# A change to a kernel

A Trainium2 kernel in raw Bass. Each change is traced through the code before it is run; then its result is given, and at the end why.

## The inputs

From the reference program:

~~~python
kernel_name = 'mk_perceiver_d1_seqx_r4_e643f4'
~~~

The reference program's inputs, by name, type and shape:

~~~text
x: float32 [32, 64, 256]
ctx_1024: float32 [32, 1601, 256]
_lenS2: int32 [32]
L0_xattn_Wk: float32 [256, 256]
L0_xattn_bk: float32 [256]
L0_xattn_Wq: float32 [256, 256]
L0_xattn_bq: float32 [256]
L0_xattn_Wv: float32 [256, 256]
L0_xattn_bv: float32 [256]
L0_attn_W_w: float32 [768, 256]
L0_attn_W_b: float32 [768]
L0_attn_proj_w: float32 [256, 256]
L0_attn_proj_b: float32 [256]
L0_attn_ln_g: float32 [256]
L0_attn_ln_b: float32 [256]
L0_attn_rpb: float32 [1023, 16]
L0_ffn_w_gate: float32 [768, 256]
L0_ffn_w_up: float32 [768, 256]
L0_ffn_w_down: float32 [256, 768]
~~~

## The kernel

This version passes the check below. Parts that the changes do not touch are left out, as marked.

~~~python
from contextlib import ExitStack
import numpy as np
import concourse.bass as bass
from concourse import mybir
ALU = mybir.AluOpType
ACT = mybir.ActivationFunctionType
AX = mybir.AxisListType
F32 = mybir.dt.float32
F16 = mybir.dt.float16
I32 = mybir.dt.int32
P = 128
B, SQ, D, H = 32, 64, 256, 16
DH = D // H
LK = 1601
KT = D // P
ROWS = B * SQ
TILES = ROWS // P
PAIRS = H // 2
NT = -(-LK // P)
LAST = LK - (NT - 1) * P
CH = 512
HALF = 2 * CH
NCH = -(-LK // CH)
W_SCALE = 256.0
MASK = 32768.0
ROW_M, ROW_MASK, KROWS = 96, 104, 105
Q_SCALE = 0.25 / W_SCALE
LN_EPS = 1e-5
ROUND = 12582912.0
VW = DH + 1
def chunk(c):
    return c * CH, min((c + 1) * CH, LK)
C_ID, C_HM, C_DM, C_IQ, C_HQ = 0, 128, 130, 138, 202
C_ALL = C_HQ + 2
# ... lines 35 to 45 left out
SCHEDULE = [
# ... lines 47 to 62 left out
UNITS = [x for x in SCHEDULE if x[0] in ("K", "V", "MX", "MT", "OT")]
PER = {k: sum(x[0] == k for x in SCHEDULE) for k in ("K", "V", "MX", "MT", "OT", "ST", "PV", "CH", "QS")}
RING = 3
OSTEPS = 5
A_MX = 16
def k_part(i):
    if i < 6:
        return slice(i % 2, i % 2 + 1), *chunk(i // 2)
    return slice(0, KT), *chunk(3)
def k_written(n, i):
    return (PER["K"] + 1) * n + (i + 1 if i < 6 else 8)
def mx_part(i):
    if i < A_MX:
        return i // 4, [(i // 4 + 4 * (i % 4 // 2), 0)], i % 2
# ... lines 77 to 84 stand in the diff
    dve.wait_ge(step, first + 2)
    dve.tensor_tensor(t, t, ve, ALU.mult).then_inc(step, 1)
    dve.wait_ge(step, first + 3)
    dve.tensor_scalar(t, t, -0.5, 1.5, ALU.mult, ALU.add).then_inc(step, 1)
    dve.wait_ge(step, first + 4)
    dve.tensor_tensor(r, r, t, ALU.mult).then_inc(step, 1)
    dve.wait_ge(step, first + 5)
def cross_attention(nc, sb, ctx, dram):
    def alloc(name, shape, dt):
        return ctx.enter_context(nc.sbuf_tensor(name, shape, dt))
    def psum(name, shape):
        return ctx.enter_context(nc.psum_tensor(name, shape, F32))
    def sem(name):
        return ctx.enter_context(nc.semaphore(name))
# ... lines 99 to 104 stand in the diff
    WV_HI = alloc("WV_HI", [P, KT, D], F16)
    WV_LO = alloc("WV_LO", [P, KT, D], F16)
    BQ = alloc("BQ", [P, KT], F32)
    BK = alloc("BK", [P, KT], F32)
    BV = alloc("BV", [P, D], F32)
    LENI = alloc("LENI", [P, B], I32)
    LEN = alloc("LEN", [P, B], F32)
    LENP = alloc("LENP", [B, 1], F32)
    LENPI = alloc("LENPI", [B, 1], I32)
# ... lines 114 to 119 left out
    STK_MEM = [alloc(f"STK{u}", [P, PAIRS * LK], F16) for u in range(2)]
    STK = [mem[:, :].rearrange("p (j t) -> p j t", j=PAIRS) for mem in STK_MEM]
    V = [alloc(f"V{u}", [P, NT, H, VW], F32) for u in range(2)]
    PR = alloc("PR", [P, 2, H * SQ], F32)
    QSTK = alloc("QSTK", [P, PAIRS, ROWS], F16)
    QS = alloc("QS", [P, 2, PAIRS, 2, SQ], F16)
    MXP = alloc("MXP", [P, PAIRS, NCH], F32)
    MCOL = alloc("MCOL", [P, P], F32)
# ... lines 128 to 131 left out
    O_PS = psum("O_PS", [P, 512])
    W_PS = [psum(f"W_PS{i}", [P, 512]) for i in range(RING)]
    V1 = V[1][:, :, :, :].rearrange("p t h v -> p (t h v)")
    TOKI = V1[0:B, 0:LK]
    KMH = V1[0:B, LK + 1:2 * LK + 1].bitcast(F16)[:, 0:LK]
    QMR = V1[32:33, 0:ROWS // 2].bitcast(F16)
# ... lines 138 to 157 stand in the diff
    stk_a = [sem(f"stk_a{c}") for c in range(4)]
    stk_b = [sem(f"stk_b{c}") for c in range(4)]
    v_ps, v_sb = sem("v_ps"), sem("v_sb")
    qs_ready = sem("qs_ready")
# ... lines 162 to 185 stand in the diff
                break
        if kind == "K":
            need(eng, k_32, k_written(at + 2, i))
        elif kind == "V":
            need(eng, v_sb, PER["V"] * (at + 1) + i + 1)
        elif kind == "MX":
            need(eng, mx_done, PER["MX"] * (at + 1) + i + 1)
        elif kind == "MT":
# ... lines 194 to 220 stand in the diff
        def load(n):
            need(sp, ctx_lo, 2 * n)
            for k in range(KT):
                sp.dma_start(CTX[:, k, :], dram["ctx_t"][bass.ds(n, 1), k * P:(k + 1) * P, :].rearrange("a p t -> p (a t)"))\
                    .then_inc(in_ctx, 16)
        def stack(n, u, half):
            lo, hi = (0, HALF) if half == 0 else (HALF, LK)
            done = stk_a if half == 0 else stk_b
            if half == 0:
                need(sp, s_ps, NT * (n - 1))
            sp.wait_ge(k_lo, PER["K"] * n + (4 if half == 0 else 7))
            if half == 0:
                sp.dma_start(STK[u][ROW_MASK:ROW_MASK + 1, :, :],
                             dram["kmask"][bass.ds(n, 1), :].rearrange("a (o t) -> a o t", o=1).broadcast_to([1, PAIRS, LK]))\
                    .then_inc(stk_m, 16)
            for c in range(4):
                rows = slice(32 * c, 32 * c + 32)
                for q, part in enumerate((K_HI, K_LO, K_HI)):
                    sp.dma_start(STK[u][32 * q:32 * q + 32, c::4, lo:hi], part[rows, :, lo:hi]).then_inc(done[c], 16)
        def query_stack(lo, hi, done):
            for c in range(4):
# ... lines 242 to 281 stand in the diff
            k32 = K32[:, i % 4, 0:size].rearrange("p (m t) -> p m t", t=hi - lo)
            pool.wait_ge(k_32, k_written(n, i))
            if i == 0:
                for c in range(4):
                    need(pool, stk_a[c], 48 * n)
            elif i == 4:
                for c in range(4):
                    need(pool, stk_b[c], 48 * n)
            zero = MCOL[:, 0:1].unsqueeze(2).broadcast_to([P, m.stop - m.start, hi - lo])
            pool.tensor_tensor(K_HI[:, m, lo:hi], k32, zero, ALU.add).then_inc(k_hi, 1)
            pool.wait_ge(k_hi, PER["K"] * n + i + 1)
            pool.tensor_tensor(K_LO[:, m, lo:hi], k32, K_HI[:, m, lo:hi], ALU.subtract).then_inc(k_lo, 1)
        def ctx_low(n, u, half):
            lo, hi = (0, HALF) if half == 0 else (HALF, LK)
# ... lines 296 to 328 stand in the diff
                    free_bank(pe, b, pos)
                    bank = W_PS[pos % RING]
                if kind == "ST":
                    par = (u + i) % 2
                    if i == 0:
                        pe.wait_ge(m_rows, b + 1)
                    need(pe, p_sb, NT * b + i - 1)
                    m = P if i < NT - 1 else LAST
                    for j in range(PAIRS):
                        last = pe.matmul(S_PS[par][0:m, j * 2 * SQ:(j + 1) * 2 * SQ],
                                         STK[u][0:KROWS, j, i * P:i * P + m], QS[0:KROWS, u, j, :, :],
                                         start=True, stop=True)
                    last.then_inc(s_ps, 1)
                elif kind == "PV":
                    par = (u + i) % 2
                    m = P if i < NT - 1 else LAST
# ... lines 345 to 350 stand in the diff
                        last = pe.matmul(O_PS[r:r + VW, (h // 4) * SQ:(h // 4 + 1) * SQ],
                                         V[u][0:m, i, h, :], PR[0:m, par, h * SQ:(h + 1) * SQ],
                                         start=(i == 0 and h < 4), stop=(i == NT - 1), skip_group_check=True)
                    last.then_inc(pv_done, 1)
                elif kind == "K":
                    n = b + 2
                    ms, lo, hi = k_part(i)
# ... lines 358 to 364 left out
                elif kind == "V":
                    for s in range(2 if i < 6 else 1):
                        t = 2 * i + s
                        lo, hi = t * P, min((t + 1) * P, LK)
# ... lines 369 to 371 left out
                                             start=(e == 0), stop=(e == 5), skip_group_check=True)
                    last.then_inc(v_ps, 1)
                elif kind == "MX":
                    n = b + 1
                    c, todo, at = mx_part(i)
                    lo, hi = chunk(at)
# ... lines 378 to 385 stand in the diff
                        pe.wait_ge(stk_b[c], 48 * (n + 1))
                    for j, s in todo:
                        last = pe.matmul(bank[:, s * LAST:s * LAST + hi - lo], QS[0:KROWS, w, j, :, :],
                                         STK[w][0:KROWS, j, lo:hi], start=True, stop=True, skip_group_check=True)
                    last.then_inc(mx_ps, 1)
                elif kind == "MT":
                    pe.wait_ge(m_col, b + 2)
                    pe.transpose(bank[:, 0:P], MCOL[:, :], CST[:, C_ID:C_ID + P]).then_inc(m_ps, 1)
# ... lines 394 to 398 left out
        def turn(r):
            for t in range(4 * r, 4 * r + 4):
                pe.wait_ge(xn_ready, t + 1)
                if t % 2 == 0 and t >= 4:
                    pe.wait_ge(xt_lo, t // 2 - 1)
                for k in range(KT):
                    last = pe.transpose(XT_BANK[t // 2 % 2][:, (2 * k + t % 2) * P:(2 * k + t % 2 + 1) * P],
                                        XN[:, t % 4, k * P:(k + 1) * P], CST[:, C_ID:C_ID + P])
                last.then_inc(xt_ps, 1)
# ... lines 408 to 435 stand in the diff
            last = pe.transpose(W_PS[0][0:SQ, g4 * P:(g4 + 1) * P], OSB[:, g4, :], CST[:, C_ID:C_ID + P])
# ... lines 437 to 460 stand in the diff
                    m = P if i < NT - 1 else LAST
                    act.wait_ge(s_ps, NT * b + i + 1)
                    need(act, pv_done, NT * b + i - 1)
                    nc.scalar.activation(PR[0:m, par, :], S_PS[par][0:m, :], ACT.Exp).then_inc(p_sb, 1)
                elif kind == "K":
                    n = b + 2
                    ms, lo, hi = k_part(i)
                    act.wait_ge(k_ps, PER["K"] * n + i + 1)
                    need(act, k_lo, PER["K"] * n + i - 3)
                    for s, m in enumerate(range(ms.start, ms.stop)):
                        cols = slice(s * LAST, s * LAST + hi - lo)
                        nc.scalar.activation(K32[:, i % 4, cols], bank[:, cols], ACT.Identity,
                                             bias=BK[:, m:m + 1], scale=1 / W_SCALE).then_inc(k_32, 1)
                elif kind == "V":
                    n = b + 1
                    act.wait_ge(v_ps, PER["V"] * n + i + 1)
                    need(act, pv_done, NT * (n - 1))
                    t0, t1, m = (2 * i, 2 * i + 2, P) if i < 6 else (12, 13, LAST)
# ... lines 479 to 518 stand in the diff
            need(dve, v_ps, PER["V"] * (n - 1))
            dve.tensor_copy(CTX_HI[:, u, :, lo:hi], CTX[:, :, lo:hi]).then_inc(ctx_hi, 1)
        def query_stack(n, w):
            need(dve, s_ps, NT * (n - 1))
            for a in range(2):
                dve.tensor_scalar(QS[0:KROWS, w, :, a, :], QSTK[0:KROWS, :, bass.ds(n * SQ, SQ)],
                                  CST[0:KROWS, C_HQ + a:C_HQ + a + 1], None, ALU.mult).then_inc(qs_ready, 1)
        def part_max(n, i, bank):
            dve.wait_ge(mx_ps, PER["MX"] * n + i + 1)
            if i == 0:
                need(dve, m_col, n)
            if i < 24:
                _, todo, at = mx_part(i)
                j = todo[0][0]
                dve.tensor_reduce(MXP[:, j, at:at + 1], bank[:, :], AX.X, ALU.max).then_inc(mx_done, 1)
            else:
                g4 = 4 * (i - 24)
                dve.tensor_reduce(MXP[:, g4:g4 + 4, 3], bank[:, 0:4 * LAST].rearrange("p (j t) -> p j t", j=4),
                                  AX.X, ALU.max).then_inc(mx_done, 1)
            if i == PER["MX"] - 1:
                dve.wait_ge(mx_done, PER["MX"] * (n + 1))
                need(dve, m_ps, n)
                dve.tensor_reduce(MCOL[:, ROW_M:ROW_M + PAIRS], MXP[:, :, :], AX.X, ALU.max).then_inc(m_col, 1)
        def max_rows(n, w, bank):
            dve.wait_ge(m_ps, n + 1)
            rows = slice(ROW_M, ROW_M + PAIRS)
            dve.tensor_tensor(QS[rows, w].rearrange("p j a q -> p j (a q)"),
# ... lines 546 to 557 stand in the diff
            dve.tensor_tensor(OTMP[rows], heads[:, :, 0:DH], RDEN[rows, :].unsqueeze(2).broadcast_to([SQ, H, DH]),
                              ALU.mult).then_inc(o_step, 1)
            dve.wait_ge(o_step, o + 2)
# ... lines 561 to 574 stand in the diff
                elif kind == "MX":
                    part_max(n, i, bank)
# ... lines 577 to 591 stand in the diff
                dve.tensor_tensor(XT_LO[:, :, cols], XT_BANK[v % 2].rearrange("p (k r) -> p k r", k=KT),
# ... lines 593 to 652 stand in the diff
def self_attention(nc, sb, ctx, dram):
    def alloc(name, shape, dt):
        return ctx.enter_context(nc.sbuf_tensor(name, shape, dt))
    def psum(name, shape):
        return ctx.enter_context(nc.psum_tensor(name, shape, F32))
    def sem(name):
        return ctx.enter_context(nc.semaphore(name))
    X, CST, STAT = sb["X"], sb["CST"], sb["STAT"]
    XN = alloc("XN2", [P, TILES, D], F32)
    XHI = alloc("XHI", [P, KT, ROWS], F16)
    XLO = alloc("XLO", [P, KT, ROWS], F16)
    MV = alloc("MV2", [P, TILES, 2], F32)
    VE, SD, RS, VT = (alloc(s, [P, TILES], F32) for s in ("VE2", "SD2", "RS2", "VT2"))
# ... lines 666 to 668 left out
    BQK = alloc("BQK", [P, 4], F32)
# ... lines 670 to 676 left out
    V = alloc("V2", [P, TILES, D], F32)
# ... lines 678 to 681 left out
    T = alloc("T", [P, 2, PAIRS, 2, SQ], F32)
    MX = alloc("MX2", [P, 2, PAIRS, 2], F32)
    SM = alloc("SM2", [P, 2, PAIRS, 2], F32)
    PT = XHI[:, :, :].rearrange("p k r -> p (k r)").bitcast(F32).rearrange("p (u j r) -> p u j r", u=2, j=PAIRS)
    OT = XLO[:, 0, :].bitcast(F32).rearrange("p (u g r) -> p u g r", u=2, g=4)
    S_PS = [psum(f"S2_PS{i}", [P, 1024]) for i in range(2)]
    T_PS = psum("T2_PS", [P, 1024])
    O_PS = psum("O2_PS", [P, 512])
# ... lines 690 to 694 left out
    sm = {s: sem(s) for s in names}
# ... lines 696 to 698 left out
    def _(sp):
        sp.dma_start(WRAW[:, :, :], dram["w_t"].rearrange("(k p) n -> p k n", p=P)).then_inc(sm["in_w2"], 16)
        sp.dma_start(BQK[:, :], dram["bqk"]).then_inc(sm["in_small"], 16)
        for tile, name in ((BV, "bv2"), (BP, "bp"), (LG, "ln_g"), (LB, "ln_b")):
            sp.dma_start(tile[:, :], dram[name].rearrange("(a d) -> a d", a=1).broadcast_to([P, D])).then_inc(sm["in_small"], 16)
# ... lines 704 to 726 left out
    def need(eng, s, value):
        if isinstance(value, int) and value <= 0:
            return
        eng.wait_ge(s, value)
    @block.tensor
    def _(pe):
# ... lines 733 to 741 left out
        for i in range(16):
            m, lo = qk_unit(i)
# ... lines 744 to 751 left out
        for v in range(TILES // 2):
# ... lines 753 to 756 left out
            for s in range(2):
                lo = (2 * v + s) * P
# ... lines 759 to 768 left out
        def body(s, u):
# ... lines 770 to 808 left out
    def _(act):
# ... lines 810 to 816 left out
        for i in range(16):
            m, lo = qk_unit(i)
            act.wait_ge(sm["qk_ps"], i + 1)
            nc.scalar.activation(QK_HI[:, m, lo:lo + CH], RINGS[2 + i % 2], ACT.Identity,
                                 bias=BQK[:, m:m + 1], scale=1 / W_SCALE).then_inc(sm["qk_hi"], 1)
        act.wait_ge(sm["v2_sb"], TILES // 2)
        act.wait_ge(sm["zeroed"], 2)
        def body(s, u):
            if live(s, 2):
                t = s - 2
                act.wait_ge(sm["p2_ps"], t + 1)
                need(act, sm["pv2"], t - 1)
                nc.scalar.activation(PT[:, u, :, :], T_PS[:, :].rearrange("p (j r) -> p j r", j=PAIRS), ACT.Copy)\
                    .then_inc(sm["pt_sb"], 1)
            if live(s, 2):
                t = s - 2
                act.wait_ge(sm["pv2"], t + 1)
                need(act, sm["y_ps"], t - 1)
                nc.scalar.activation(OT[:, u, :, :], O_PS[:, :].rearrange("p (g r) -> p g r", g=4), ACT.Copy)\
                    .then_inc(sm["ot_sb"], 1)
            if live(s, 1):
                t = s - 1
                need(act, sm["pv2"], t - 1)
                for w in range(2):
                    rows = slice(64 * w, 64 * w + 64)
                    nc.scalar.activation(VS[rows, 1 - u, w, :], V[rows, bass.ds(t, 1), :].rearrange("p a d -> p (a d)"), ACT.Copy)\
                        .then_inc(sm["vs"], 1)
            if live(s, 0):
                act.wait_ge(sm["t_sub"], s + 1)
                nc.scalar.activation(T[:, u], T[:, u], ACT.Exp).then_inc(sm["t_exp"], 1)
# ... lines 847 to 854 left out
    def _(pool):
# ... lines 856 to 861 left out
        for i in range(16):
            m, lo = qk_unit(i)
# ... lines 864 to 869 left out
        def body(s, u):
            if live(s, 1):
                t = s - 1
                pool.wait_ge(sm["t_sum"], 2 * t + 2)
                pool.tensor_tensor(T[:, 1 - u], T[:, 1 - u], SM[:, 1 - u].unsqueeze(3).broadcast_to([P, PAIRS, 2, SQ]),
                                   ALU.mult).then_inc(sm["t_norm"], 1)
            if live(s, 0):
                pool.wait_ge(sm["t_max"], s + 1)
                pool.tensor_tensor(T[:, u], T[:, u], MX[:, u].unsqueeze(3).broadcast_to([P, PAIRS, 2, SQ]),
                                   ALU.subtract).then_inc(sm["t_sub"], 1)
# ... lines 880 to 886 left out
    def _(dve):
# ... lines 888 to 897 left out
        for v in range(TILES // 2):
            cols = slice(2 * v * P, (2 * v + 2) * P)
# ... lines 900 to 928 left out
        def body(s, u):
            if live(s, 1):
                t = s - 1
                dve.wait_ge(sm["t_exp"], t + 1)
                need(dve, sm["t_norm"], t - 1)
                dve.tensor_reduce(SM[:, 1 - u], T[:, 1 - u], AX.X, ALU.add).then_inc(sm["t_sum"], 1)
                dve.wait_ge(sm["t_sum"], 2 * t + 1)
                dve.reciprocal(SM[:, 1 - u], SM[:, 1 - u]).then_inc(sm["t_sum"], 1)
            if live(s, 0):
                dve.wait_ge(sm["s2_ps"], s + 1)
                need(dve, sm["p2_ps"], s - 1)
                for w in range(2):
                    dve.scalar_tensor_tensor(T[:, u, :, w, :],
                                             S_PS[u][:, :].rearrange("p (j w k) -> p j w k", j=PAIRS, w=2)[:, :, w, :],
                                             1 / 16, BIAS[:, :, :], ALU.mult, ALU.add).then_inc(sm["t_a"], 1)
                dve.wait_ge(sm["t_a"], 2 * s + 2)
                need(dve, sm["t_sub"], s - 1)
                dve.tensor_reduce(MX[:, u], T[:, u], AX.X, ALU.max).then_inc(sm["t_max"], 1)
            if live(s, -1):
                queries(s + 1, 1 - u)
            if live(s, 3):
                t = s - 3
                dve.wait_ge(sm["y_ps"], t + 1)
                y = XN[:, bass.ds(t, 1), :].rearrange("p a d -> p (a d)")
                dve.tensor_tensor(y, Y_PS[:, 0:D], y, ALU.add).then_inc(sm["y_sb"], 1)
                dve.wait_ge(sm["y_sb"], t + 1)
                dve.bn_stats(STAT[:, bass.ds(t, 1), :].rearrange("p a s -> p (a s)"), y).then_inc(sm["y_stat"], 1)
# ... lines 956 to 974 left out
def feed_forward(nc, sb, ctx, dram):
    def alloc(name, shape, dt):
        return ctx.enter_context(nc.sbuf_tensor(name, shape, dt))
    def psum(name, shape):
        return ctx.enter_context(nc.psum_tensor(name, shape, F32))
    X, CST = sb["X"], sb["CST"]
    NBLK = INNER * D // P // WBLOCK
    XN = alloc("XN3", [P, TILES, D], F32)
    XT_HI, XT_LO = alloc("XT3_HI", [P, KT, ROWS], F16), alloc("XT3_LO", [P, KT, ROWS], F16)
    MV = alloc("MV3", [P, TILES, 2], F32)
    VE, SD, RS, VT = (alloc(s, [P, TILES], F32) for s in ("VE3", "SD3", "RS3", "VT3"))
# ... lines 986 to 1003 left out
    W_PS = [psum(f"W3_PS{i}", [P, 512]) for i in range(6)]
# ... lines 1005 to 1054 left out
            pool.tensor_tensor(blk, blk, wide(WI), ALU.mult).then_inc(sm["w_step"], 1)
            pool.wait_ge(sm["w_step"], n + 1)
            pool.tensor_scalar(blk, blk, ROUND, ROUND, ALU.add, ALU.subtract).then_inc(sm["w_step"], 1)
            pool.wait_ge(sm["w_step"], n + 2)
            pool.tensor_scalar(blk, blk, -W_MAX - 1, W_MAX, ALU.max, ALU.min).then_inc(sm["w_step"], 1)
            pool.wait_ge(sm["w_step"], n + 3)
            pool.tensor_tensor(blk, blk, wide(WS), ALU.mult).then_inc(sm["w_step"], 1)
# ... lines 1062 to 1200 left out
        for lo, hi in OUT_COLS:
# ... lines 1202 to 1244 left out
            dve.tensor_copy(A1[0:1, col], A1[0:1, col]).then_inc(sm["scale"], 1)
        scales(0)
        for t in range(TILES):
            dve.tensor_scalar(XN[:, t, :], XN[:, t, :], INV[:, 0:1], ROUND, ALU.mult, ALU.add).then_inc(sm["xr"], 1)
# ... lines 1249 to 1330 left out
        for c, (lo, hi) in enumerate(OUT_COLS):
# ... lines 1332 to 1342 left out
def program(nc, out, **dram):
    with ExitStack() as top:
        kmask = nc.dram_tensor("kmask", (B, LK), F16).ap()
        sb = {"X": top.enter_context(nc.sbuf_tensor("X", [P, TILES, D], F32)),
              "CST": top.enter_context(nc.sbuf_tensor("CST", [P, C_ALL], F32)),
              "STAT": top.enter_context(nc.sbuf_tensor("STAT", [P, TILES, 6], F32))}
        dram = dict(dram, kmask=kmask, out=out)
# ... lines 1350 to 1356 left out
    rows = np.zeros((4, 32, 4, D), w.dtype)
# ... lines 1358 to 1360 left out
    index = np.arange(SQ)[None, :] - np.arange(SQ)[:, None] + SQ - 1
# ... lines 1362 to 1369 left out
        wq_t=c(np.asarray(inp["L0_xattn_Wq"]).T), bq=c(np.asarray(inp["L0_xattn_bq"]).reshape(KT, P).T),
# ... lines 1371 to 1376 left out
        cst=constants(), tok=np.arange(LK, dtype=np.float32).reshape(1, LK))
# ... lines 1378 to 1390 left out
~~~

## The check

Each version is built for the chip and then run in the instruction-level simulator with its race detector on. The run must end, and the outputs must be finite and agree with the reference within bounds. A version can fail by a data race, a semaphore race, a deadlock, NaN or inf, wrong values, a read of memory that it has not written, or a refusal by the build. The simulator fills memory that was never written with NaN and refuses most reads of bytes that still belong to an earlier tile.

## Change 1, to the kernel above

~~~diff
--- before.py
+++ after.py
@@ -77,8 +77,8 @@
     if i < 24:
         return i % 8 // 2, [(i % 8 // 2 + 4 * (i % 2), 0)], 2
     return None, [(4 * (i - 24) + s, s) for s in range(4)], 3
-def inverse_deviation(dve, ve, sd, r, t, step, sqrt_ready, first):
-    dve.wait_ge(sqrt_ready, 1)
+def inverse_deviation(dve, ve, sd, r, t, step, sqrt_ready, roots, first):
+    dve.wait_ge(sqrt_ready, roots)
     dve.reciprocal(r, sd).then_inc(step, 1)
     dve.wait_ge(step, first + 1)
     dve.tensor_tensor(t, r, r, ALU.mult).then_inc(step, 1)
@@ -99,6 +99,7 @@
     X, CST, STAT = sb["X"], sb["CST"], sb["STAT"]
     MV = alloc("MV", [P, TILES, 2], F32)
     RSTD = alloc("RSTD", [P, TILES], F32)
+    NMR = alloc("NMR", [P, TILES], F32)
     VE, SD, VT = alloc("VE", [P, TILES], F32), alloc("SD", [P, TILES], F32), alloc("VT", [P, TILES], F32)
     WK_HI = alloc("WK_HI", [P, KT, D], F16)
     WK_LO = alloc("WK_LO", [P, KT, D], F16)
@@ -138,20 +139,24 @@
     XN = V1[:, 2500:2500 + 4 * D].rearrange("p (a d) -> p a d", a=4)
     PRF = PR[:, :, :].rearrange("p a r -> p (a r)")
     W_RAW = [PRF[:, i * KT * D:(i + 1) * KT * D].rearrange("p (k n) -> p k n", k=KT) for i in range(3)]
-    Q32 = PRF[:, 0:KT * CH].rearrange("p (m r) -> p m r", m=KT)
+    Q32 = [PRF[:, i * KT * CH:(i + 1) * KT * CH].rearrange("p (m r) -> p m r", m=KT) for i in range(2)]
     XT_HI, XT_LO = (STK_MEM[1][:, i * KT * ROWS:(i + 1) * KT * ROWS].rearrange("p (k r) -> p k r", k=KT) for i in range(2))
     QMASK = STK_MEM[1][:, 2 * KT * ROWS:2 * KT * ROWS + 2 * ROWS].bitcast(F32)
     WQ_HI, WQ_LO = (CTX_HI[:, 1, i, 0:KT * D].rearrange("p (k n) -> p k n", k=KT) for i in range(2))
     XT_BANK = [S_PS[0][:, i * CH:(i + 1) * CH] for i in range(2)]
     Q_BANK = [S_PS[1][:, i * CH:(i + 1) * CH] for i in range(2)]
     QCH = ROWS // CH
-    in_x, in_cst, in_wq, in_b, in_tok, in_ctx = (sem(s) for s in ("in_x", "in_cst", "in_wq", "in_b", "in_tok", "in_ctx"))
+    EARLY = CH // P
+    LATE = 2 * EARLY + 6
+    in_x0, in_x1, in_cst, in_wq, in_b, in_tok, in_ctx = (sem(s) for s in ("in_x0", "in_x1", "in_cst", "in_wq", "in_b", "in_tok", "in_ctx"))
     in_wk, in_wv = sem("in_wk"), sem("in_wv")
-    ln_step, ln_stat, xn_ready, xt_ps, xt_hi, xt_lo = (sem(s) for s in ("ln_step", "ln_stat", "xn_ready", "xt_ps", "xt_hi", "xt_lo"))
-    wk_step, wq_step, wv_step = sem("wk_step"), sem("wq_step"), sem("wv_step")
-    mask_ready, mask_out, init_done, pool_init, stk_ones = (sem(s) for s in ("mask_ready", "mask_out", "init_done", "pool_init", "stk_ones"))
-    root_ready, q_mask, q_ps, q_32, q_hi, q_lo = (sem(s) for s in ("root_ready", "q_mask", "q_ps", "q_32", "q_hi", "q_lo"))
+    stat, len_step, xn_ready, xt_ps, xt_hi, xt_lo = (sem(s) for s in ("stat", "len_step", "xn_ready", "xt_ps", "xt_hi", "xt_lo"))
+    w_step = sem("w_step")
+    mask_ready, mask_out, zeroed, constant = (sem(s) for s in ("mask_ready", "mask_out", "zeroed", "constant"))
+    root, q_mask, q_ps, q_32, q_hi, q_lo0, q_lo = (sem(s) for s in ("root", "q_mask", "q_ps", "q_32", "q_hi", "q_lo0", "q_lo"))
     q_zero, q_first, q_rest = sem("q_zero"), sem("q_first"), sem("q_rest")
+    WQ_DONE, WK_DONE, WV_DONE = 3, 6, 9
+    V_ONES, STK_ONES = (2, 4), (3, 5)
     ctx_hi, ctx_lo = sem("ctx_hi"), sem("ctx_lo")
     k_ps, k_hi, k_32, k_lo = sem("k_ps"), sem("k_hi"), sem("k_32"), sem("k_lo")
     stk_m = sem("stk_m")
@@ -162,24 +167,21 @@
     mx_ps, mx_done, m_col, m_ps, m_rows = (sem(s) for s in ("mx_ps", "mx_done", "m_col", "m_ps", "m_rows"))
     s_ps, p_sb, pv_done, o_sb, o_ps, o_step = (sem(s) for s in ("s_ps", "p_sb", "pv_done", "o_sb", "o_ps", "o_step"))
     def need(eng, s, value):
-        if isinstance(value, int) and value <= 0:
-            return
-        eng.wait_ge(s, value)
+        if value > 0:
+            eng.wait_ge(s, value)
+    def flags(b):
+        return 0 <= b, 0 <= b + 1 < B, 0 <= b + 2 < B
     def skipped(kind, b):
-        if not isinstance(b, int):
-            return False
-        if kind == "K":
-            return not 0 <= b + 2 < B
         if kind == "OT":
             return b < 1
-        return not 0 <= b + 1 < B
+        return not flags(b)[{"ST": 0, "PV": 0, "K": 2, "CH": 2}.get(kind, 1)]
     def free_bank(eng, b, pos):
         at, p = b, pos
         while True:
             p -= RING
             if p < 0:
                 at, p = at - 1, max(q for q in range(len(UNITS)) if q % RING == pos % RING)
-                if isinstance(at, int) and at < -2:
+                if at < -2:
                     return
             kind, i = UNITS[p]
             if not skipped(kind, at):
@@ -194,27 +196,10 @@
             need(eng, m_rows, at + 2)
         elif kind == "OT":
             need(eng, o_step, OSTEPS * (at - 1) + 2)
-    def items(b, attend, prepare, ahead):
+    def items(b):
         for kind, i in SCHEDULE:
-            if kind in ("ST", "PV") and not attend:
-                continue
-            if kind in ("QS", "V", "MX", "MT") and not prepare:
-                continue
-            if kind in ("K", "CH") and not ahead:
-                continue
-            if kind == "OT" and isinstance(b, int) and b < 1:
-                continue
-            yield kind, i, (UNITS.index((kind, i)) if (kind, i) in UNITS else None)
-    def run(eng, body):
-        for b in range(2):
-            body(0, b, True, True, True, True)
-        with eng.Fori(1, B // 2 - 2) as g:
-            body(g, 0, True, True, True, True)
-            body(g, 1, True, True, True, True)
-        body(B // 2 - 2, 0, True, True, True, True)
-        body(B // 2 - 2, 1, True, True, True, False)
-        body(B // 2 - 1, 0, True, True, False, False)
-        body(B // 2 - 1, 1, True, False, False, False)
+            if not skipped(kind, b):
+                yield kind, i, (UNITS.index((kind, i)) if (kind, i) in UNITS else None)
     block = ctx.enter_context(nc.Block())
     @block.sync
     def _(sp):
@@ -242,40 +227,42 @@
                 rows = slice(32 * c, 32 * c + 32)
                 for q, part in enumerate((XT_HI, XT_HI, XT_LO)):
                     sp.dma_start(QSTK[32 * q:32 * q + 32, c::4, lo:hi], part[rows, :, lo:hi]).then_inc(done, 16)
+            sp.dma_start(QSTK[ROW_MASK:ROW_MASK + 1, :, lo:hi], QMR[:, lo:hi].unsqueeze(1).broadcast_to([1, PAIRS, hi - lo]))\
+                .then_inc(done, 16)
+        x = dram["x"].rearrange("(t p) d -> p t d", p=P)
+        sp.dma_start(X[:, 0:EARLY, :], x[:, 0:EARLY, :]).then_inc(in_x0, 16)
         sp.dma_start(W_RAW[0], dram["wk_t"].rearrange("(k p) n -> p k n", p=P)).then_inc(in_wk, 16)
         load(0)
-        sp.dma_start(X[:, :, :], dram["x"].rearrange("(t p) d -> p t d", p=P)).then_inc(in_x, 16)
+        sp.dma_start(X[:, EARLY:TILES, :], x[:, EARLY:TILES, :]).then_inc(in_x1, 16)
         sp.wait_ge(mask_ready, 1)
         sp.dma_start(dram["kmask"], KMH).then_inc(mask_out, 16)
+        sp.wait_ge(q_hi, 1)
+        sp.wait_ge(q_lo0, 1)
+        sp.wait_ge(q_mask, 3)
+        query_stack(0, CH, q_first)
         load(1)
         sp.wait_ge(mask_out, 16)
         stack(0, 0, 0)
-        sp.wait_ge(q_lo, 1)
-        sp.wait_ge(q_mask, 3)
-        sp.wait_ge(q_zero, 1)
-        query_stack(0, CH, q_first)
-        sp.dma_start(QSTK[ROW_MASK:ROW_MASK + 1, :, :], QMR.unsqueeze(1).broadcast_to([1, PAIRS, ROWS])).then_inc(q_first, 16)
         stack(0, 0, 1)
-        sp.wait_ge(q_lo, QCH)
+        sp.wait_ge(q_hi, QCH)
+        sp.wait_ge(q_lo, QCH - 1)
+        sp.wait_ge(q_mask, 6)
         query_stack(CH, ROWS, q_rest)
         load(2)
         sp.wait_ge(q_first, 16 * 13)
-        sp.wait_ge(q_rest, 16 * 12)
-        def body(g, u, attend, prepare, ahead, fetch):
-            b = 2 * g + u
-            if prepare:
-                stack(b + 1, 1 - u, 0)
-                stack(b + 1, 1 - u, 1)
-            if fetch:
+        sp.wait_ge(q_rest, 16 * 13)
+        for b in range(B - 1):
+            stack(b + 1, (b + 1) % 2, 0)
+            stack(b + 1, (b + 1) % 2, 1)
+            if b + 3 < B:
                 load(b + 3)
-        run(sp, body)
     @block.gpsimd
     def _(pool):
-        pool.memset(MCOL[:, :], 0.0).then_inc(pool_init, 1)
-        pool.memset(V[0][:, :, :, DH:VW], 1.0).then_inc(pool_init, 1)
+        pool.memset(MCOL[:, :], 0.0).then_inc(constant, 1)
+        pool.memset(V[0][:, :, :, DH:VW], 1.0).then_inc(constant, 1)
         ones = float(np.ones(2, np.float16).view(np.float32)[0])
-        pool.wait_ge(pool_init, 2)
-        pool.memset(STK_MEM[0][ROW_M:ROW_MASK, :].bitcast(F32), ones).then_inc(stk_ones, 1)
+        pool.wait_ge(constant, V_ONES[0])
+        pool.memset(STK_MEM[0][ROW_M:ROW_MASK, :].bitcast(F32), ones).then_inc(constant, 1)
         def k_low(n, i):
             m, lo, hi = k_part(i)
             size = (m.stop - m.start) * (hi - lo)
@@ -296,33 +283,37 @@
             pool.wait_ge(ctx_hi, 2 * n + half + 1)
             pool.tensor_tensor(CTX_LO[:, u, :, lo:hi], CTX[:, :, lo:hi], CTX_HI[:, u, :, lo:hi],
                                ALU.subtract).then_inc(ctx_lo, 1)
-        def body(g, u, attend, prepare, ahead, fetch):
-            b = 2 * g + u
-            for kind, i, _ in items(b, attend, prepare, ahead):
+        def body(b):
+            u = b % 2
+            for kind, i, _ in items(b):
                 if kind == "K":
                     k_low(b + 2, i)
                 elif kind == "CH":
                     ctx_low(b + 2, u, i)
-        pool.wait_ge(stk_ones, 1)
-        body(-1, 0, False, False, True, True)
-        for r in range(QCH):
+        pool.wait_ge(constant, STK_ONES[0])
+        body(-2)
+        for r in range(1, QCH):
             cols = slice(r * CH, (r + 1) * CH)
             pool.wait_ge(q_hi, r + 1)
-            pool.tensor_tensor(XT_LO[:, :, cols], Q32, XT_HI[:, :, cols], ALU.subtract).then_inc(q_lo, 1)
-        body(-1, 1, False, True, True, True)
+            pool.tensor_tensor(XT_LO[:, :, cols], Q32[r % 2], XT_HI[:, :, cols], ALU.subtract).then_inc(q_lo, 1)
+        pool.wait_ge(q_lo, QCH - 1)
+        pool.memset(QSTK[ROW_M:ROW_MASK, :, CH:ROWS].bitcast(F32), 0.0).then_inc(q_zero, 1)
+        pool.wait_ge(q_zero, 1)
+        body(-1)
         pool.wait_ge(q_first, 16 * 13)
-        pool.wait_ge(q_rest, 16 * 12)
-        pool.memset(V[1][:, :, :, DH:VW], 1.0).then_inc(pool_init, 1)
-        pool.wait_ge(pool_init, 3)
-        pool.memset(STK_MEM[1][ROW_M:ROW_MASK, :].bitcast(F32), ones).then_inc(stk_ones, 1)
-        pool.wait_ge(stk_ones, 2)
-        run(pool, body)
+        pool.wait_ge(q_rest, 16 * 13)
+        pool.memset(V[1][:, :, :, DH:VW], 1.0).then_inc(constant, 1)
+        pool.wait_ge(constant, V_ONES[1])
+        pool.memset(STK_MEM[1][ROW_M:ROW_MASK, :].bitcast(F32), ones).then_inc(constant, 1)
+        pool.wait_ge(constant, STK_ONES[1])
+        for b in range(B):
+            body(b)
     @block.tensor
     def _(pe):
-        def body(g, u, attend, prepare, ahead, fetch):
-            b = 2 * g + u
+        def body(b):
+            u = b % 2
             w = 1 - u
-            for kind, i, pos in items(b, attend, prepare, ahead):
+            for kind, i, pos in items(b):
                 if pos is not None:
                     if kind == "OT":
                         pe.wait_ge(in_cst, 16)
@@ -345,6 +336,8 @@
                     if i == 0:
                         need(pe, o_sb, b)
                         pe.wait_ge(v_sb, PER["V"] * (b + 1))
+                        if b < 2:
+                            pe.wait_ge(constant, V_ONES[b])
                     pe.wait_ge(p_sb, NT * b + i + 1)
                     for h in range(H):
                         r = 32 * (h % 4)
@@ -378,8 +371,8 @@
                     if i == 0:
                         pe.wait_ge(stk_m, 16 * (n + 1))
                         pe.wait_ge(qs_ready, 2 * (n + 1))
-                        if isinstance(n, int) and n < 2:
-                            pe.wait_ge(stk_ones, n + 1)
+                        if n < 2:
+                            pe.wait_ge(constant, STK_ONES[n])
                     if i < A_MX and i % 4 == 0:
                         pe.wait_ge(stk_a[c], 48 * (n + 1))
                     elif A_MX <= i < 24 and i % 2 == 0:
@@ -408,28 +401,28 @@
         def query(r):
             pe.wait_ge(xt_lo, 2 * r + 2)
             need(pe, q_32, KT * r)
+            pe.wait_ge(w_step, WQ_DONE)
             parts = [(WQ_HI, XT_HI), (WQ_HI, XT_LO), (WQ_LO, XT_HI)]
             for m in range(KT):
                 for e, (a, k) in enumerate([(x, k) for x in parts for k in range(KT)]):
                     last = pe.matmul(Q_BANK[m], a[0][:, k, m * P:(m + 1) * P], a[1][:, k, r * CH:(r + 1) * CH],
                                      start=(e == 0), stop=(e == 5))
             last.then_inc(q_ps, 1)
-        pe.wait_ge(wk_step, 3)
-        body(-1, 0, False, False, True, True)
         pe.wait_ge(in_cst, 16)
         turn(0)
+        query(0)
+        pe.wait_ge(w_step, WK_DONE)
+        body(-2)
         turn(1)
-        pe.wait_ge(wq_step, 3)
-        for r in range(QCH):
+        for r in range(1, QCH):
             query(r)
-            if r + 2 < QCH:
-                turn(r + 2)
-        pe.wait_ge(wv_step, 3)
-        pe.wait_ge(init_done, 2)
-        pe.wait_ge(pool_init, 2)
-        body(-1, 1, False, True, True, True)
-        pe.wait_ge(pool_init, 3)
-        run(pe, body)
+            if r + 1 < QCH:
+                turn(r + 1)
+        pe.wait_ge(w_step, WV_DONE)
+        pe.wait_ge(zeroed, 1)
+        pe.wait_ge(constant, 1)
+        for b in range(-1, B):
+            body(b)
         pe.wait_ge(o_sb, B)
         pe.wait_ge(o_step, OSTEPS * (B - 2) + 2)
         for g4 in range(4):
@@ -437,24 +430,24 @@
         last.then_inc(o_ps, 1)
     @block.scalar
     def _(act):
+        act.dma_start(CST[:, :], dram["cst"]).then_inc(in_cst, 16)
+        act.dma_start(W_RAW[1], dram["wq_t"].rearrange("(k p) n -> p k n", p=P)).then_inc(in_wq, 16)
         small = ((LENI[:, :], dram["lens"].broadcast_to([P, B])), (LENPI[:, :], dram["lens"].rearrange("a b -> b a")),
                  (BQ[:, :], dram["bq"]), (BK[:, :], dram["bk"]),
                  (BV[:, :], dram["bv"].rearrange("(a d) -> a d", a=1).broadcast_to([P, D])))
         for dst, src in small:
             act.dma_start(dst, src).then_inc(in_b, 16)
         act.dma_start(TOKI, dram["tok"].broadcast_to([B, LK])).then_inc(in_tok, 16)
-        act.dma_start(CST[:, :], dram["cst"]).then_inc(in_cst, 16)
-        act.dma_start(W_RAW[1], dram["wq_t"].rearrange("(k p) n -> p k n", p=P)).then_inc(in_wq, 16)
         act.dma_start(W_RAW[2], dram["wv_t"].rearrange("(k p) n -> p k n", p=P)).then_inc(in_wv, 16)
         def o_copy(b):
             act.wait_ge(pv_done, NT * (b + 1))
             need(act, o_ps, b)
             nc.scalar.activation(OSB[:, :, :], O_PS[:, 0:4 * SQ].rearrange("p (g q) -> p g q", g=4), ACT.Copy)\
                 .then_inc(o_sb, 1)
-        def body(g, u, attend, prepare, ahead, fetch):
-            b = 2 * g + u
+        def body(b):
+            u = b % 2
             w = 1 - u
-            for kind, i, pos in items(b, attend, prepare, ahead):
+            for kind, i, pos in items(b):
                 bank = W_PS[pos % RING] if pos is not None else None
                 if kind == "ST":
                     par = (u + i) % 2
@@ -479,40 +472,56 @@
                     nc.scalar.activation(V[w][0:m, t0:t1, :, 0:DH],
                                          bank[0:m, 0:(t1 - t0) * D].rearrange("p (t h d) -> p t h d", t=t1 - t0, h=H),
                                          ACT.Copy, scale=1 / W_SCALE).then_inc(v_sb, 1)
-            if attend:
+            if b >= 0:
                 o_copy(b)
         def normal_high(r):
             for v in (2 * r, 2 * r + 1):
                 act.wait_ge(xt_ps, 2 * v + 2)
                 nc.scalar.activation(XT_HI[:, :, 2 * v * P:(2 * v + 2) * P], XT_BANK[v % 2].rearrange("p (k r) -> p k r", k=KT),
                                      ACT.Copy).then_inc(xt_hi, 1)
+        def query_high(r):
+            act.wait_ge(q_32, KT * (r + 1))
+            nc.scalar.activation(XT_HI[:, :, r * CH:(r + 1) * CH], Q32[r % 2], ACT.Copy).then_inc(q_hi, 1)
+        def normal_rows(r):
+            for t in range(4 * r, 4 * r + 4):
+                act.wait_ge(xt_ps, t - 3)
+                nc.scalar.activation(XN[:, t % 4, :], X[:, t, :], ACT.Identity, bias=NMR[:, t:t + 1], scale=RSTD[:, t:t + 1])\
+                    .then_inc(xn_ready, 1)
+        act.wait_ge(stat, 2 * EARLY + 1)
+        nc.scalar.activation(SD[:, 0:EARLY], VE[:, 0:EARLY], ACT.Sqrt).then_inc(root, 1)
+        normal_high(0)
+        query_high(0)
         act.wait_ge(in_b, 16 * 5)
-        body(-1, 0, False, False, True, True)
-        act.wait_ge(ln_stat, 2 * TILES + 1)
-        nc.scalar.activation(SD[:, :], VE[:, :], ACT.Sqrt).then_inc(root_ready, 1)
-        normal_high(0)
+        body(-2)
+        act.wait_ge(stat, LATE + 2 * (TILES - EARLY) + 1)
+        nc.scalar.activation(SD[:, EARLY:TILES], VE[:, EARLY:TILES], ACT.Sqrt).then_inc(root, 1)
+        act.wait_ge(stat, LATE + 2 * (TILES - EARLY) + 7)
+        normal_rows(1)
         normal_high(1)
-        for r in range(QCH):
-            act.wait_ge(q_32, KT * (r + 1))
-            nc.scalar.activation(XT_HI[:, :, r * CH:(r + 1) * CH], Q32, ACT.Copy).then_inc(q_hi, 1)
-            if r + 2 < QCH:
-                normal_high(r + 2)
-        body(-1, 1, False, True, True, True)
-        act.wait_ge(q_lo, QCH)
-        act.wait_ge(wv_step, 3)
+        for r in range(1, QCH):
+            if r + 1 < QCH:
+                normal_rows(r + 1)
+            query_high(r)
+            if r + 1 < QCH:
+                normal_high(r + 1)
+        body(-1)
+        act.wait_ge(q_lo, QCH - 1)
+        act.wait_ge(w_step, WV_DONE)
         act.wait_ge(q_first, 16 * 13)
-        act.wait_ge(q_rest, 16 * 12)
-        run(act, body)
+        act.wait_ge(q_rest, 16 * 13)
+        for b in range(B):
+            body(b)
     @block.vector
     def _(dve):
-        dve.memset(O_PS[:, :], 0.0).then_inc(init_done, 1)
-        def split_w(raw, hi, lo, landed, step):
+        dve.memset(O_PS[:, :], 0.0).then_inc(zeroed, 1)
+        dve.memset(QSTK[ROW_M:ROW_MASK, :, 0:CH].bitcast(F32), 0.0).then_inc(zeroed, 1)
+        def split_w(raw, hi, lo, landed, first):
             dve.wait_ge(landed, 16)
-            dve.tensor_scalar(raw, raw, W_SCALE, None, ALU.mult).then_inc(step, 1)
-            dve.wait_ge(step, 1)
-            dve.tensor_copy(hi, raw).then_inc(step, 1)
-            dve.wait_ge(step, 2)
-            dve.tensor_tensor(lo, raw, hi, ALU.subtract).then_inc(step, 1)
+            dve.tensor_scalar(raw, raw, W_SCALE, None, ALU.mult).then_inc(w_step, 1)
+            dve.wait_ge(w_step, first + 1)
+            dve.tensor_copy(hi, raw).then_inc(w_step, 1)
+            dve.wait_ge(w_step, first + 2)
+            dve.tensor_tensor(lo, raw, hi, ALU.subtract).then_inc(w_step, 1)
         def ctx_high(n, u, half):
             lo, hi = (0, HALF) if half == 0 else (HALF, LK)
             dve.wait_ge(in_ctx, 16 * KT * (n + 1))
@@ -546,12 +555,12 @@
                               bank[rows, 0:P].unsqueeze(1).broadcast_to([PAIRS, PAIRS, P]),
                               CST[rows, C_DM:C_DM + PAIRS].unsqueeze(2).broadcast_to([PAIRS, PAIRS, P]),
                               ALU.mult).then_inc(m_rows, 1)
-        def out_rows(b, u, tile, bank):
+        def out_rows(b, bank):
             o = OSTEPS * b
-            rows = slice(64 * u, 64 * u + 64)
+            tile = b // 2
+            rows = slice(64 * (b % 2), 64 * (b % 2) + 64)
             dve.wait_ge(o_ps, b + 1)
-            if not isinstance(b, int) or b > 0:
-                dve.wait_ge(o_step, o)
+            need(dve, o_step, o)
             heads = bank[0:SQ, :].rearrange("p (h d) -> p h d", h=H)
             dve.reciprocal(RDEN[rows, :], heads[:, :, DH]).then_inc(o_step, 1)
             dve.wait_ge(o_step, o + 1)
@@ -561,14 +570,14 @@
             o2 = OTMP[rows].rearrange("p h d -> p (h d)")
             dve.tensor_tensor(o2, o2, BV[rows, :], ALU.add).then_inc(o_step, 1)
             dve.wait_ge(o_step, o + 3)
-            xr = X[rows, bass.ds(tile, 1), :].rearrange("p a d -> p (a d)")
+            xr = X[rows, tile, :]
             dve.tensor_tensor(xr, xr, o2, ALU.add).then_inc(o_step, 1)
             dve.wait_ge(o_step, o + 4)
-            dve.bn_stats(STAT[rows, bass.ds(tile, 1), :].rearrange("p a s -> p (a s)"), xr).then_inc(o_step, 1)
-        def body(g, u, attend, prepare, ahead, fetch):
-            b = 2 * g + u
+            dve.bn_stats(STAT[rows, tile, :], xr).then_inc(o_step, 1)
+        def body(b):
+            u = b % 2
             n, w = b + 1, 1 - u
-            for kind, i, pos in items(b, attend, prepare, ahead):
+            for kind, i, pos in items(b):
                 bank = W_PS[pos % RING] if pos is not None else None
                 if kind == "QS":
                     query_stack(n, w)
@@ -577,15 +586,10 @@
                 elif kind == "MT":
                     max_rows(n, w, bank)
                 elif kind == "OT":
-                    out_rows(b - 1, 1 - u, g - 1 + u, bank)
+                    out_rows(b - 1, bank)
                 elif kind == "CH":
                     ctx_high(b + 2, u, i)
-        def normal_rows(r):
-            for t in range(4 * r, 4 * r + 4):
-                if t >= 4:
-                    dve.wait_ge(xt_ps, t - 3)
-                dve.tensor_scalar(XN[:, t % 4, :], X[:, t, :], MV[:, t, 0:1], RSTD[:, t:t + 1],
-                                  ALU.subtract, ALU.mult).then_inc(xn_ready, 1)
+        def normal_low(r):
             for v in (2 * r, 2 * r + 1):
                 cols = slice(2 * v * P, (2 * v + 2) * P)
                 dve.wait_ge(xt_hi, v + 1)
@@ -593,60 +597,86 @@
                                   XT_HI[:, :, cols], ALU.subtract).then_inc(xt_lo, 1)
         def query_rows(r):
             dve.wait_ge(q_ps, r + 1)
-            need(dve, q_lo, r)
+            if r == 0:
+                dve.wait_ge(w_step, WK_DONE)
+            if r == 1:
+                dve.wait_ge(w_step, WV_DONE)
+            if r >= 2:
+                dve.wait_ge(q_hi, r - 1)
+            if r == 2:
+                dve.wait_ge(q_lo0, 1)
+            if r == 3:
+                dve.wait_ge(q_lo, 1)
             for m in range(KT):
-                dve.scalar_tensor_tensor(Q32[:, m, :], Q_BANK[m], BQ[:, m:m + 1], QMASK[:, r * CH:(r + 1) * CH],
+                dve.scalar_tensor_tensor(Q32[r % 2][:, m, :], Q_BANK[m], BQ[:, m:m + 1], QMASK[:, r * CH:(r + 1) * CH],
                                          ALU.add, ALU.mult).then_inc(q_32, 1)
-        split_w(W_RAW[0], WK_HI[:, :, :], WK_LO[:, :, :], in_wk, wk_step)
-        dve.memset(QSTK[ROW_M:P, :, :].rearrange("p j r -> p (j r)").bitcast(F32), 0.0).then_inc(q_zero, 1)
+        def statistics(tiles, landed, base):
+            dve.wait_ge(landed, 16)
+            for t in tiles:
+                dve.bn_stats(STAT[:, t, :], X[:, t, :]).then_inc(stat, 1)
+            dve.wait_ge(stat, base + len(tiles))
+            for t in tiles:
+                dve.bn_aggr(MV[:, t, :], STAT[:, t, :]).then_inc(stat, 1)
+            dve.wait_ge(stat, base + 2 * len(tiles))
+            span = slice(tiles[0], tiles[-1] + 1)
+            dve.tensor_scalar(VE[:, span], MV[:, span, 1], LN_EPS, None, ALU.add).then_inc(stat, 1)
+            return span, base + 2 * len(tiles) + 1
+        def query_mask(lo, hi, first):
+            b0, b1 = lo // SQ, hi // SQ
+            qm = QMASK[:, lo:hi].rearrange("p (b q) -> p b q", q=SQ)
+            dve.tensor_tensor(qm, CST[:, C_IQ:C_IQ + SQ].unsqueeze(1).broadcast_to([P, b1 - b0, SQ]),
+                              LEN[:, b0:b1].unsqueeze(2).broadcast_to([P, b1 - b0, SQ]), ALU.is_lt).then_inc(q_mask, 1)
+            dve.wait_ge(q_mask, first + 1)
+            dve.tensor_scalar(QMR[:, lo:hi], QMASK[32:33, lo:hi], MASK, None, ALU.mult).then_inc(q_mask, 1)
+            dve.wait_ge(q_mask, first + 2)
+            dve.tensor_scalar(QMASK[:, lo:hi], QMASK[:, lo:hi], Q_SCALE, None, ALU.mult).then_inc(q_mask, 1)
+            dve.wait_ge(q_mask, first + 3)
+        early, first = statistics(list(range(EARLY)), in_x0, 0)
+        split_w(W_RAW[1], WQ_HI, WQ_LO, in_wq, 0)
+        inverse_deviation(dve, VE[:, early], SD[:, early], RSTD[:, early], VT[:, early], stat, root, 1, first)
+        for t in range(EARLY):
+            dve.tensor_scalar(XN[:, t % 4, :], X[:, t, :], MV[:, t, 0:1], RSTD[:, t:t + 1],
+                              ALU.subtract, ALU.mult).then_inc(xn_ready, 1)
+        dve.wait_ge(in_cst, 16)
         dve.wait_ge(in_b, 16 * 5)
-        dve.tensor_copy(LEN[:, :], LENI[:, :]).then_inc(init_done, 1)
-        dve.tensor_scalar(BQ[:, :], BQ[:, :], W_SCALE, None, ALU.mult).then_inc(ln_step, 1)
-        dve.tensor_copy(LENP[:, :], LENPI[:, :]).then_inc(ln_step, 1)
-        dve.wait_ge(ln_step, 2)
+        dve.tensor_copy(LEN[:, :], LENI[:, :]).then_inc(len_step, 1)
+        dve.tensor_scalar(BQ[:, :], BQ[:, :], W_SCALE, None, ALU.mult).then_inc(len_step, 1)
+        dve.tensor_copy(LENP[:, :], LENPI[:, :]).then_inc(len_step, 1)
+        dve.wait_ge(len_step, 3)
+        query_mask(0, CH, 0)
+        normal_low(0)
+        split_w(W_RAW[0], WK_HI[:, :, :], WK_LO[:, :, :], in_wk, 3)
+        body(-2)
+        query_rows(0)
+        dve.wait_ge(q_hi, 1)
+        dve.tensor_tensor(XT_LO[:, :, 0:CH], Q32[0], XT_HI[:, :, 0:CH], ALU.subtract).then_inc(q_lo0, 1)
         dve.wait_ge(in_tok, 16)
         dve.tensor_scalar(KMH, TOKI, LENP[:, 0:1], -MASK, ALU.is_ge, ALU.mult).then_inc(mask_ready, 1)
-        body(-1, 0, False, False, True, True)
-        dve.wait_ge(in_x, 16)
-        for t in range(TILES):
-            dve.bn_stats(STAT[:, t, :], X[:, t, :]).then_inc(ln_stat, 1)
-        dve.wait_ge(ln_stat, TILES)
-        for t in range(TILES):
-            dve.bn_aggr(MV[:, t, :], STAT[:, t, :]).then_inc(ln_stat, 1)
-        dve.wait_ge(ln_stat, 2 * TILES)
-        dve.tensor_scalar(VE[:, :], MV[:, :, 1], LN_EPS, None, ALU.add).then_inc(ln_stat, 1)
-        split_w(W_RAW[1], WQ_HI, WQ_LO, in_wq, wq_step)
-        dve.wait_ge(in_cst, 16)
-        dve.wait_ge(init_done, 2)
-        qm = QMASK.rearrange("p (b q) -> p b q", b=B)
-        dve.tensor_tensor(qm, CST[:, C_IQ:C_IQ + SQ].unsqueeze(1).broadcast_to([P, B, SQ]),
-                          LEN[:, :].unsqueeze(2).broadcast_to([P, B, SQ]), ALU.is_lt).then_inc(q_mask, 1)
-        dve.wait_ge(q_mask, 1)
-        inverse_deviation(dve, VE[:, :], SD[:, :], RSTD[:, :], VT[:, :], ln_stat, root_ready, 2 * TILES + 1)
-        dve.wait_ge(mask_out, 16)
-        dve.tensor_scalar(QMR, QMASK[32:33], MASK, None, ALU.mult).then_inc(q_mask, 1)
-        dve.wait_ge(q_mask, 2)
-        dve.tensor_scalar(QMASK, QMASK, Q_SCALE, None, ALU.mult).then_inc(q_mask, 1)
-        normal_rows(0)
-        normal_rows(1)
-        dve.wait_ge(q_mask, 3)
-        for r in range(QCH):
+        late, first = statistics(list(range(EARLY, TILES)), in_x1, LATE)
+        split_w(W_RAW[2], WV_HI[:, :, :], WV_LO[:, :, :], in_wv, 6)
+        query_mask(CH, ROWS, 3)
+        inverse_deviation(dve, VE[:, late], SD[:, late], RSTD[:, late], VT[:, late], stat, root, 2, first)
+        dve.scalar_tensor_tensor(NMR[:, late], MV[:, late, 0], -1.0, RSTD[:, late], ALU.mult, ALU.mult).then_inc(stat, 1)
+        normal_low(1)
+        for r in range(1, QCH):
             query_rows(r)
-            if r + 2 < QCH:
-                normal_rows(r + 2)
-        split_w(W_RAW[2], WV_HI[:, :, :], WV_LO[:, :, :], in_wv, wv_step)
+            if r + 1 < QCH:
+                normal_low(r + 1)
+        dve.wait_ge(zeroed, 2)
         dve.wait_ge(q_first, 16 * 13)
-        body(-1, 1, False, True, True, True)
-        dve.wait_ge(q_rest, 16 * 12)
-        run(dve, body)
-        out_rows(B - 1, 1, TILES - 1, W_PS[0])
+        body(-1)
+        dve.wait_ge(q_rest, 16 * 13)
+        dve.wait_ge(q_zero, 1)
+        for b in range(B):
+            body(b)
+        out_rows(B - 1, W_PS[0])
         dve.wait_ge(o_step, OSTEPS * B)
 def deviations(dve, stat, mv, ve, sd, r, t, step, root_ready, base=0):
     for i in range(TILES):
         dve.bn_aggr(mv[:, i, :], stat[:, i, :]).then_inc(step, 1)
     dve.wait_ge(step, base + TILES)
     dve.tensor_scalar(ve, mv[:, :, 1], LN_EPS, None, ALU.add).then_inc(step, 1)
-    inverse_deviation(dve, ve, sd, r, t, step, root_ready, base + TILES + 1)
+    inverse_deviation(dve, ve, sd, r, t, step, root_ready, 1, base + TILES + 1)
     dve.scalar_tensor_tensor(t, mv[:, :, 0], -1.0, r, ALU.mult, ALU.mult).then_inc(step, 1)
 LN_ROOT = TILES + 1
 LN_STEPS = TILES + 7
~~~

### Trace

1. Hunks in order.
 - `inverse_deviation` takes `roots`.
 - `NMR` is added, 64 bytes per partition.
 - `Q32` becomes two halves of `PRF`. Semaphores are split or merged into `in_x0/in_x1`, `stat`, `len_step`, `w_step`, `zeroed`, `constant`, `root`, `q_lo0`.
 - `need`, `flags`, `skipped`, `free_bank` and `items` use integers only, and `Fori` is unrolled.
 - SP: X is loaded in two parts, the query stack of columns 0:512 is issued earlier, and the mask row moves into `query_stack`.
 - Pool: low parts cover r=1..3 only, and half of the QSTK zeroing is added.
 - PE: `query(0)` moves before `body(-2)`, and the constant waits change.
 - ACT: DMAs are reordered, and `normal_rows` for r>=1 and `query_high` are added.
 - DVE: the prologue is rebuilt, `out_rows` is reindexed, and `deviations` passes 1.

2. `stat` counts, with EARLY=512/128=4 and LATE=14. Early: 4 bn_stats, 4 bn_aggr and one VE make 9, and ACT waits `2 * EARLY + 1`=9. `inverse_deviation` adds five, reaching 14=LATE. Late: 12+12+1 gives 39, and ACT waits 14+24+1=39. Five more make 44 and NMR makes 45; ACT waits 14+24+7=45. The inner waits use first=9 and first=39, both correct. `root` is 1 then 2. `deviations` still has one Sqrt, so 1 is right.

3. `w_step`: WQ uses first=0, WK 3, WV 6, giving totals 3, 6, 9. PRF holds 2048 floats: W_RAW at 0:512, 512:1024, 1024:1536; Q32[0] at 0:1024, Q32[1] at 1024:2048. Does Q32[0] overwrite raw weights? `query_rows(0)` waits WK_DONE, so raw 0 and 1 are finished. `query_rows(1)` waits 9, which covers raw 2 and its DMA.

4. Reuse of Q32. r=2 writes half 0: its readers are ACT `query_high(0)` (q_hi>=1) and the DVE subtraction (q_lo0>=1), and both are waited. r=3 writes half 1: it waits q_hi>=2 and q_lo>=1, and Pool's first q_lo is r=1. This closes. PR is first written by ACT at b=0, after `q_lo` 3, w_step 9 and q_first, the last of which SP issues only after q_lo0.

5. `xn_ready` now has two incrementing engines. Could an ACT increment meet PE's wait for a DVE tile? ACT runs `normal_high(0)` first, with xt_ps>=4, so PE has already passed xn_ready>=4. ACT increments start after all four DVE ones. For t=4, XN[:,0] is overwritten after xt_ps>=1; for t=8 after >=5; for t=15 after >=12. Each names the transposes of tile t-4.

6. XT banks: `turn(1)` at t=4 waits xt_lo>=1 and at t=6 waits >=2. `turn(3)` at t=12 waits 5. DVE produces xt_lo after xt_hi, so ACT has read the bank as well. Q_BANK: `query(1)` needs q_32>=2, and `query(3)` needs 6. XT_HI columns of r are overwritten after q_32, hence after q_ps. XT_LO for r=0 is written by DVE after q_ps>=1.

7. Does the prologue deadlock? PE `turn(0)` needs XN 1..4 from DVE, whose root 1 comes from ACT after stat 9. DVE `normal_low(0)` needs ACT `normal_high(0)`. PE `query(0)` needs xt_lo 2 and w_step 3. DVE then splits WK and runs `body(-2)`, which is only CH for n=0 and needs `load(0)`, issued by SP before any wait. `query_rows(0)` has q_ps 1, so ACT `query_high(0)` proceeds. ACT and PE then run K units in `body(-2)`, with Pool past constant 3. SP waits mask_ready, which DVE gives right after q_lo0; `in_x1` was issued earlier and `in_tok` and `in_wv` come from ACT. DVE waits root 2, ACT reaches it after K of n=0, and nothing in that body needs late rows.

8. The middle loop. ACT r=1: `normal_rows(2)` needs xt_ps 5..8 from `turn(1)`. `query_high(1)` needs q_32 4, from DVE after PE `query(1)` with xt_lo 4. `normal_high(2)` needs `turn(2)`, which PE issues after `query(1)` with xn_ready 9..12 already produced. r=2 repeats with `turn(3)`. At r=3 PE issues `query(3)` with xt_lo 8, and DVE waits q_lo 1, which Pool produces after q_hi 2. No cycle.

9. Mask and aliases in V1. QMR is partition 32; TOKI and KMH are partitions 0..31, so the dropped `mask_out` wait on DVE guarded no common bytes. KMH covers floats 1602 to under 2403 and XN starts at 2500. `query_mask` counts 1,2,3 then 4,5,6, and its internal waits are first+1..3. SP reads QMR[0:512] while DVE later writes 512:2048, which is disjoint. Is V[1] overwritten before the `mask_out` DMA has read KMH? ACT and Pool wait q_rest, whose DMAs SP issues after `wait_ge(mask_out, 16)`. This closes.

10. QSTK. The old memset covered 96..127; now it covers rows 96..103, with 0:512 on DVE and 512:2048 on Pool. Row 104 comes from the mask DMA, once in each `query_stack`, so each semaphore gets 13 DMAs. Reads stop at KROWS=105. At b=-1 DVE reads columns 0:64 after zeroed 2 and q_first; b>=0 follows q_rest and q_zero. DMA rows are 0..95 and 104, disjoint from the memsets. The fp32 view has even starts and strides (512, 2048), and partition 96 is a quadrant start.

11. STK_MEM[1] holds XT and QMASK. Pool fills its ones after q_first and q_rest. SP issued q_rest after q_hi 4, q_lo 3 and q_mask 6, so all readers are done, and SP stacks n=1 only after both. WQ in CTX_HI[:,1] is overwritten in DVE `body(-1)` after `query_rows(3)` saw q_ps 4.

12. `constant`: MCOL 1, V0 2, STK0 3, V1 4, STK1 5. Two Pool memsets are issued without a wait between them, and PE waits 1. Can PE pass on the wrong one? The MCOL bytes are next written by DVE after mx_ps, whose PE unit waited constant 3, and Pool gives 3 only after waiting for 2. The data are safe in either order. PV waits 2 for b=0 and 4 for b=1. `zeroed` 1 is the first DVE memset, O_PS, and VectorE is strict FIFO.

13. Unrolling. b=-2 gives only K/CH, b=-1 adds QS/V/MX/MT, b=30 drops K/CH, b=31 keeps ST/PV/OT. All equal the old flags. SP's last `load` is 31 at b=28. `out_rows(b-1)`: b=1 gives tile 0, rows 0:64; b=2 gives tile 0, rows 64:128; the final call gives tile 15, rows 64:128. The old g-1+u agrees. Its write of X follows o_ps, hence all ACT reads of X through PE.

14. ACT `normal_rows` computes x*RSTD + NMR with NMR=-mean*RSTD, the same normalization. The Trainium skill (ScalarE: Activation LUTs) allows scale and bias as per-partition pointers. NMR and RSTD for tiles 4..15 are complete at stat 45, and tiles 0..3 never use NMR.

15. No fault is found. The riskiest new access is the reuse of Q32 over raw weights and PR, closed by w_step 6/9, q_hi, q_lo0 and q_lo. Left-out lines (PE K and OT, SCHEDULE) are untouched. The residual risk is the three-dimensional bitcast and the size of the unrolled program. The forecast is a pass.

Verdict before the run: it passes the check (chance of passing: 86 in 100).

### Result

The version passed the check. It also gave the right result on a Trainium2 chip.

## Why change 1 passed

A near version failed with a data race:

~~~text
RaceCondition: Single-core race (core 0)
READ(STAT) without proper synchronization with prior op WRITE(STAT) which is DVE instruction #52, but this READ is only synchronized with DVE instructions through #51.
Prior Instruction I-23455 : DVE BNStats out=[dt.float32@STAT_set+90:[[96, 128], [1, 6]]] in=[dt.float32@X_set+3840:[[4096, 128], [1, 256]]]  update:S[stat]++1
Current Instruction I-23468 : DVE BNStatsAggregate out=[dt.float32@MV_set+30:[[32, 128], [1, 2]]] in=[dt.float32@STAT_set+90:[[96, 128], [1, 6]]]  update:S[stat]++1
~~~

From that version to this one:

~~~diff
--- before.py
+++ after.py
@@ -148,5 +148,5 @@
     QCH = ROWS // CH
     EARLY = CH // P
-    LATE = 2 * EARLY + 5
+    LATE = 2 * EARLY + 6
     in_x0, in_x1, in_cst, in_wq, in_b, in_tok, in_ctx = (sem(s) for s in ("in_x0", "in_x1", "in_cst", "in_wq", "in_b", "in_tok", "in_ctx"))
     in_wk, in_wv = sem("in_wk"), sem("in_wv")
@@ -496,5 +496,5 @@
         act.wait_ge(stat, LATE + 2 * (TILES - EARLY) + 1)
         nc.scalar.activation(SD[:, EARLY:TILES], VE[:, EARLY:TILES], ACT.Sqrt).then_inc(root, 1)
-        act.wait_ge(stat, LATE + 2 * (TILES - EARLY) + 6)
+        act.wait_ge(stat, LATE + 2 * (TILES - EARLY) + 7)
         normal_rows(1)
         normal_high(1)
~~~

The easiest break is the second use of the shared counter `stat`, whose waits are absolute. Early work adds 4 bn_stats, 4 bn_aggr and 1 `VE` write, making 9. `inverse_deviation` adds 5, making 14. `LATE = 2 * EARLY + 6` is 14, so `dve.wait_ge(stat, base + len(tiles))` waits 26, which needs all twelve late bn_stats.

The near version had `LATE = 2 * EARLY + 5`, that is 13, and waited 25. That value is met with the last bn_stats outstanding. Its message names this: the BNStats at `STAT_set+90` (tile 15, six values per tile) is instruction #52, and the aggregate reading the same address is ordered only through #51.

The ACT wait matters separately. Late work reaches 39 at `VE`, 44 after `inverse_deviation` and 45 at `NMR`. The passing wait is 14+24+7=45. The near one was 13+24+6=43, before the last `RSTD` multiply and `NMR`; with only `LATE` corrected it would be 44, still before `NMR` (not run).

The counts come from the code. The message shows that the detector wants a wait or an explicit drain that covers the earlier write, even between these two DVE instructions. The Trainium skill (VectorE: DVE Perf Modes) agrees: the DRAIN does not make a same-engine read-after-write safe.

The trace in hindsight. The forecast was right. Step 2 decided it: recounted, `stat` runs 9, 14, 26, 38, 39, 44, 45, and its "14=LATE" and "14+24+7=45" are the values the near version missed. Step 14 ties `NMR` to 45. Step 15 ranked the `Q32` reuse as riskiest, while the near failure lay in the `stat` base. One detail in step 1 is wrong: Pool takes not "half of the QSTK zeroing" but columns 512:2048, three quarters of it, as step 10 states; nothing rests on it. Steps 7 and 8 rest in part on the left-out `SCHEDULE` and PE lines for K. The pass settles, for the simulator, the doubts in step 15 about the bitcast and the unrolled size; the separate correct run on the chip shows that the program also builds and runs there.

To carry over. When a change makes one running semaphore serve a second batch of work, recount every increment of the first batch, helper calls included, and check each absolute wait of the second against it, including the last producer that another engine reads.
